# A change to a kernel

A Trainium2 kernel in Tile. Each change is traced through the code before it is run; then its result is given, and at the end why.

## The inputs

From the reference program:

~~~python
kernel_name = 'mk_adj_preln_d1_adj_512_b081c2'
def setup_inputs(seed: int = 0):
    np.random.seed(seed)
    _w = jnp.asarray
    def _rec_inputs():
        import jax
        import jax.numpy as jnp
        _gk = jax.random.key(seed)
        x = 7.22e-05 + 1 * jax.random.normal(jax.random.fold_in(_gk, 1), (128, 64, 512), jnp.float32)
        _w = (1.0 + jnp.arange(64, dtype=jnp.float32)) ** -0.5
        _w = _w / _w.mean()
        _pij = jnp.clip(0.125 * _w[:, None] * _w[None, :], 0.0, 1.0)
        _a = jax.random.uniform(jax.random.fold_in(_gk, 2), (64, 64)) < _pij
        adj = _a.astype(jnp.int32)
        return x, adj
    x, adj = _rec_inputs()
    def _L0_gnn_setup():
        import jax, jax.numpy as jnp
        import numpy as np
        LEAKY_ALPHA = 0.01
        NEG_INF = -1000000000.0
        LN_EPS = 1e-05
        def _gat_heads(x, adj, W, a):
            O = W.shape[-1]
            Wh = jnp.einsum('bnf,hfo->bhno', x, W)
            f1 = jnp.einsum('bhno,ho->bhn', Wh, a[:, :O])
            f2 = jnp.einsum('bhno,ho->bhn', Wh, a[:, O:])
            e = f1[:, :, :, None] + f2[:, :, None, :]
            e = jnp.where(e > 0, e, LEAKY_ALPHA * e)
            e = jnp.where(adj[None, None] > 0, e, NEG_INF)
            attn = jax.nn.softmax(e, axis=-1)
            return jnp.einsum('bhnm,bhmo->bhno', attn, Wh)
        key = jax.random.key(seed)
        ks = jax.random.split(key, 10)
        B, N, F_in, F_hid, H, F_out, D_ff = (8, 2048, 512, 512, 4, 512, 512)
        s = 0.05
        return {'enc_inputs': jax.random.normal(ks[0], (B, N, F_in), jnp.float32), 'adj': jax.random.randint(ks[1], (N, N), 0, 2, jnp.int32), 'W_heads': jax.random.normal(ks[2], (H, F_in, F_hid), jnp.float32) * s, 'a_heads': jax.random.normal(ks[3], (H, 2 * F_hid), jnp.float32) * s, 'W_out': jax.random.normal(ks[4], (H * F_hid, F_out), jnp.float32) * s, 'a_out': jax.random.normal(ks[5], (2 * F_out,), jnp.float32) * s, 'w1': jax.random.normal(ks[6], (F_out, D_ff), jnp.float32) * s, 'b1': jnp.zeros((D_ff,), jnp.float32), 'w2': jax.random.normal(ks[7], (D_ff, F_out), jnp.float32) * s, 'b2': jnp.zeros((F_out,), jnp.float32), 'ln_gamma': jnp.ones((F_out,), jnp.float32), 'ln_beta': jnp.zeros((F_out,), jnp.float32)}
    _L0_gnn_all = _L0_gnn_setup()
    _L0_gnn_in = {k: v for k, v in _L0_gnn_all.items() if k in ('W_heads', 'a_heads', 'W_out', 'a_out', 'w1', 'b1', 'w2', 'b2', 'ln_gamma', 'ln_beta', )}
    del _L0_gnn_all
    return {
        "x": x,
        "adj": adj,
        "L0_gnn_W_heads": _L0_gnn_in["W_heads"],
        "L0_gnn_a_heads": _L0_gnn_in["a_heads"],
        "L0_gnn_W_out": _L0_gnn_in["W_out"],
        "L0_gnn_a_out": _L0_gnn_in["a_out"],
        "L0_gnn_w1": _L0_gnn_in["w1"],
        "L0_gnn_b1": _L0_gnn_in["b1"],
        "L0_gnn_w2": _L0_gnn_in["w2"],
        "L0_gnn_b2": _L0_gnn_in["b2"],
        "L0_gnn_ln_gamma": _L0_gnn_in["ln_gamma"],
        "L0_gnn_ln_beta": _L0_gnn_in["ln_beta"],
    }
~~~

## The kernel

This version passes the check below. Parts that the changes do not touch are left out, as marked.

~~~python
from contextlib import ExitStack
import concourse.bass as bass
import concourse.tile as tile
from concourse import mybir
from concourse.bass import ts
from concourse.masks import make_identity
from concourse._compat import with_exitstack
FP = mybir.dt.float32
AF = mybir.ActivationFunctionType
ALU = mybir.AluOpType
AX = mybir.AxisListType
ALPHA = 0.01
# ... lines 13 to 18 stand in the diff
    tc: tile.TileContext,
    x: bass.AP,
    adj: bass.AP,
    W_heads: bass.AP,
    a_heads: bass.AP,
    W_out: bass.AP,
    a_out: bass.AP,
    w1: bass.AP,
    b1: bass.AP,
    w2: bass.AP,
# ... lines 29 to 32 left out
):
    nc = tc.nc
    P = 128
    B, N, F = x.shape
    H = W_heads.shape[0]
    O = W_heads.shape[2]
    FO = W_out.shape[1]
    DF = w1.shape[1]
    NB = P // N
    KC = F // P
    NT = B * N // P
    G = 4
    NG = NT // G
    Q = O // 2
    T = 2 * P
# ... lines 48 to 54 stand in the diff
    dram = ctx.enter_context(tc.tile_pool(name="dram", bufs=1, space=bass.MemoryType.DRAM))
    ps = ctx.enter_context(tc.tile_pool(name="ps", bufs=6, space=bass.MemoryType.PSUM))
    def bank(name):
        return ps.tile([P, 2, T], FP, tag="mm", name=name)
    def aux(shape, name):
        return ps.tile(shape, FP, tag="aux", name=name, bufs=2)
    ident = const.tile([P, P], FP, name="ident")
    make_identity(nc, ident)
    mhalf = const.tile([P, 1], FP, name="mhalf")
# ... lines 64 to 70 stand in the diff
    ar = wk.tile([2 * H, O], FP, tag="elu", name="ar", bufs=3)
    nc.sync.dma_start(out=ar, in_=a_heads.rearrange("h (r p) -> (h r) p", p=O))
    for t in range(1, G):
        X[t] = load(t)
    ah = wk.tile([2 * H * KC, P], FP, tag="elu", name="ah", bufs=3)
    nc.sync.dma_start(out=ah, in_=a_heads.rearrange("h (r p) -> (h r) p", p=P))
    aj = const.tile([P, N], mybir.dt.int32, name="aj")
    for b in range(NB):
        nc.sync.dma_start(out=aj[ts(b, N), :], in_=adj)
# ... lines 80 to 82 left out
    headrow = const.tile([P, H], FP, name="headrow")
    isf = const.tile([P, 2], FP, name="isf")
    isq = const.tile([P, 2, 2], FP, name="isq")
    wa = const.tile([P, KC, 32], FP, name="wa")
    def masks():
        nc.vector.memset(wa, 0.0)
        id32 = const.tile([P, 32], FP, name="id32")
        nc.vector.tensor_reduce(id32, ident.rearrange("p (j r) -> p r j", r=32), AX.X, ALU.add)
        nc.vector.tensor_add(headrow, id32[:, 0:H], id32[:, H:2 * H])
        nc.vector.tensor_reduce(isf, id32[:, 0:2 * H].rearrange("p (c h) -> p c h", c=2), AX.X, ALU.add)
        for q in range(2):
            par = sm.tile([P, 1], FP, tag="par", name=f"par{q}")
            nc.vector.tensor_reduce(
                par, ident.rearrange("p (a q r) -> p q a r", a=2, q=2)[:, q], AX.XY, ALU.add
            )
            nc.vector.tensor_scalar(isq[:, q], isf, par, None, ALU.mult)
        nc.vector.memset(blkones, 0.0)
        for b in range(NB):
            nc.vector.memset(blkones[ts(b, N), b, :], 1.0)
        nc.vector.tensor_scalar(negm, aj, 0.0, None, ALU.is_gt)
        nc.vector.tensor_scalar(negm, negm, NEG, -NEG, ALU.mult, ALU.add)
        nc.vector.tensor_add(eye, ident[:, 0:N], ident[:, N:2 * N])
    mats = [W_heads[h] for h in range(H)]
    mats += [W_out[h * O:(h + 1) * O, :] for h in range(H)]
    mats += [w1, w2]
    M1, M2 = 2 * H, 2 * H + 1
# ... lines 109 to 117 stand in the diff
        ab = []
        for c in range(2):
            pb = bank(f"pab{m}_{c}").rearrange("p a b -> p (a b)")
            r = 2 * m + c
            nc.tensor.matmul(
                pb, ident[0:2 * H, r:r + 1].to_broadcast([2 * H, P]), ar, start=True, stop=True
            )
            ab.append(pb)
        return ab
    def turn_a():
# ... lines 128 to 140 stand in the diff
                )
    def fold_pe(m, aT):
        pw = aux([P, KC, 2], "pwa")
        for k in range(KC):
            pt = bank(f"pwt{m}_{k}").rearrange("p a b -> p (a b)").rearrange("p (o q) -> p o q", o=KC)
            for o in range(KC):
                nc.tensor.transpose(pt[:, o, :], MT[m][:, k, ts(o, P)], ident)
            wT = wk.tile([P, KC, P], FP, tag="elu", name=f"wT{m}_{k}", bufs=3)
            nc.scalar.copy(wT, pt)
            for o in range(KC):
                nc.tensor.matmul(
                    pw[:, k, :], wT[:, o, :], aT[:, m, :, o],
                    start=(k == 0 and o == 0), stop=(o == KC - 1), skip_group_check=True,
                )
        nc.scalar.copy(wa[:, :, m:m + H + 1:H], pw)
    def weight_sums(m, after=None):
        w = MT.pop(m)
        b11, b12 = w[:, 0:2, 0:Q], w[:, 0:2, Q:O]
        b21, b22 = w[:, 2:4, 0:Q], w[:, 2:4, Q:O]
        tag = stages[m]
        if tag[1] == "t":
            s = [big.tile([P, 2, 2, Q], FP, tag=f"{tag}{i}", name=f"pt{m}_{i}") for i in range(2)]
        else:
            both = big.tile([P, 2, 2, 2, Q], FP, tag=tag, name=f"pt{m}")
            s = [both[:, 0], both[:, 1]]
        first = nc.gpsimd.tensor_tensor(s[0][:, 0], b12, b11, ALU.subtract)
        if after is not None:
            tc.add_manual_dep(
                first.ins, after.ins.name,
                mybir.DependencyInfo(mybir.DependencyClass.Sync, mybir.DependencyReason.DATA),
                reason="the sums do not disturb VectorE before",
            )
# ... lines 173 to 179 stand in the diff
            for p, i in ((5, 0), (6, 1), (7, 2), (4, 3)):
                DIRECT[m, p] = s[i // 2][:, i % 2]
    def piece(m, p):
        if (m, p) in DIRECT:
            return DIRECT.pop((m, p))
        w = ring.tile([P, 2, Q], FP, tag="w", name=f"w{m}_{p}")
        if p in (1, 2, 3):
            r, c = {1: (0, 0), 2: (1, 0), 3: (1, 1)}[p]
            src = mats[m][r * Q:(r + 1) * Q, c * Q:(c + 1) * Q].rearrange("(k p) o -> p k o", p=P)
# ... lines 189 to 194 stand in the diff
    def nothing():
        pass
    def flush_late():
        while late:
            late.pop(0)()
    def run(steps, side=()):
        side, done = list(side), 0
        for i, fn in enumerate(steps):
            fn()
            while done * len(steps) < (i + 1) * len(side):
                side[done]()
                done += 1
    def unit(name, product, post, order):
        own = {1: 1, 2: 1, 5: 5, 3: 5, 6: 6, 7: 6, 4: 6}
        gb, sb = {}, {}
# ... lines 210 to 216 stand in the diff
                post(nm, sb[nm])
            elif p == 2:
                post("c11", gb[1])
            elif p == 7:
                post("c22", gb[6], sb["s5"], gb[1])
            elif p == 3:
                post("c12", gb[5], sb["t"], gb[5])
            else:
                post("c21", gb[6])
        def part(p, i, n):
            def fn():
                if i == 0:
                    subs[p] = product(p)
                    if p == own[p]:
                        gb[p] = bank(f"g{p}_{name}")
                subs[p][i](gb[own[p]], p == own[p] and i == 0)
                if i == n - 1:
                    with tc.high_priority(AHEAD):
                        after(p)
            return fn
        subs = {}
        n = product(None)
        return [part(p, i, n) for p in order for i in range(n)]
    def product_t(m, blocks):
        def product(p):
            def fn(bk, start):
                w, a = piece(m, p), blocks(p)
                for o in range(2):
                    for k in range(2):
                        nc.tensor.matmul(
                            bk[:, o, :], w[:, k, ts(o, P)], a[:, k, :],
                            start=start and o == 0 and k == 0, stop=k == 1, skip_group_check=True,
                        )
            return 1 if p is None else [fn]
        return product
    def product_n(ms, blocks):
        def product(p):
            def part(i):
                def fn(bk, start):
                    w, a = piece(ms[i], p), blocks(p, i)
                    for k in range(2):
                        for j in range(2):
                            nc.tensor.matmul(
                                bk[:, j, :], a[:, k, ts(j, P)], w[:, k, :],
                                start=start and k == 0 and j == 0,
                                stop=i == len(ms) - 1 and k == 1, skip_group_check=True,
                            )
                return fn
            return len(ms) if p is None else [part(i) for i in range(len(ms))]
        return product
    def sums(eng, s1, a11, a12, a22, s2, s3, s4):
        eng.tensor_tensor(s2, s1, a11, ALU.subtract)
        eng.tensor_tensor(s4, a12, s2, ALU.subtract)
        eng.tensor_tensor(s3, a22, s2, ALU.subtract)
    def new_sums(name):
        return [wk.tile([P, 2, T], FP, tag=f"zs{i}", name=f"zs{i}_{name}") for i in (2, 3, 4)]
    def norm_stats(src, tag, t):
        st = sm.tile([P, 6], FP, tag=tag + "st", name=f"{tag}st{t}")
        nc.vector.bn_stats(st, src)
        mv = sm.tile([P, 2], FP, tag=tag + "mv", name=f"{tag}mv{t}")
        nc.vector.bn_aggr(mv, st)
        ve = sm.tile([P, 1], FP, tag=tag + "ve", name=f"{tag}ve{t}")
        nc.vector.tensor_scalar(ve, mv[:, 1:2], EPS, None, ALU.add)
        rstd = sm.tile([P, 1], FP, tag=tag + "rs", name=f"{tag}rs{t}")
        nc.gpsimd.tensor_tensor(rstd, ve, mhalf, ALU.pow)
        return mv[:, 0:1], rstd
    def norm1(t):
        if t not in X:
            X[t] = load(t)
# ... lines 286 to 293 stand in the diff
    LR = {}
    HT = {}
    def transpose_h(t):
        pt = aux([P, KC, P], f"pth{t}")
        for k in range(KC):
            nc.tensor.transpose(pt[:, k, :], HN[t][:, ts(k, P)], ident)
        HT[t] = wk.tile([P, KC, P], FP, tag="hT", name=f"hT{t}", bufs=4)
        nc.scalar.copy(HT[t], pt)
    def project_f(g):
        pf = aux([P, P], f"pf{g}")
        for k in range(KC):
            for j in range(G):
                nc.tensor.matmul(
                    pf[32 * j:32 * j + 32], wa[:, k, :], HT[G * g + j][:, k, :],
                    start=(k == 0), stop=(k == KC - 1), skip_group_check=True,
                )
        L = sm.tile([P, 2, P], FP, tag="L", name=f"L{g}", bufs=1)
        for q in range(2):
            nc.scalar.activation(L[:, q], pf, AF.Identity, bias=isq[:, q, 1:2], scale=isq[:, q, 0:1])
        U = sm.tile([P, P], FP, tag="U", name=f"U{g}", bufs=1)
        nc.vector.tensor_scalar(U, pf, isf[:, 1:2], isf[:, 0:1], ALU.mult, ALU.add)
        R = sm.tile([P, H, P], FP, tag="R", name=f"R{g}", bufs=1)
        eng = nc.vector if g == 0 else nc.gpsimd
        eng.tensor_tensor(
            R, U[:, None, :].to_broadcast([P, H, P]), headrow[:, :, None].to_broadcast([P, H, P]),
            ALU.mult,
        )
        LR[g] = L, R
    def scores1(g):
        L, R = LR.pop(g)
        pe = [aux([P, 2, H * N], f"s1pe{g}_{a}") for a in range(2)]
        for q in range(2):
            for a in range(2):
                for b in range(NB):
                    rows, cols = slice(64 * a, 64 * a + 64), slice(b * N, (b + 1) * N)
                    nc.tensor.matmul(
                        pe[a][cols, q, :].rearrange("p (h m) -> p h m", h=H), L[rows, q, cols],
                        R[rows, :, cols], start=(q == 0), stop=True, skip_group_check=True,
# ... lines 332 to 334 left out
    def softmax(pe, f1, q, tag, t):
        w = "s1" if q == 8 else "s2"
        e = sm.tile([P, q, N], FP, tag=w + "e", name=f"{tag}e{t}", bufs=1)
        mask = negm[:, None, :].to_broadcast([P, q, N])
        if f1 is None:
            nc.vector.tensor_tensor(e, pe, mask, ALU.add)
        else:
            nc.vector.tensor_tensor(e, pe, f1[:, :, None].to_broadcast([P, q, N]), ALU.add)
            nc.vector.tensor_tensor(e, e, mask, ALU.add)
        nc.vector.scalar_tensor_tensor(e, e, ALPHA, e, ALU.mult, ALU.max)
        mx = sm.tile([P, q], FP, tag=w + "mx", name=f"{tag}mx{t}")
        nc.vector.tensor_reduce(mx, e, AX.X, ALU.max)
        nc.vector.tensor_tensor(e, e, mx[:, :, None].to_broadcast([P, q, N]), ALU.subtract)
        nc.scalar.activation(e, e, AF.Exp)
        s = sm.tile([P, q], FP, tag=w + "s", name=f"{tag}s{t}")
        nc.vector.tensor_reduce(s, e, AX.X, ALU.add)
        r = sm.tile([P, q], FP, tag=w + "r", name=f"{tag}r{t}")
        nc.vector.reciprocal(r, s)
        if q == 8:
            A = sm.tile([P, 2, H + 1, N], FP, tag=w + "A", name=f"{tag}A{t}", bufs=1)
            nc.vector.tensor_tensor(
                A[:, :, 0:H], e.rearrange("p (t h) m -> p t h m", h=H),
                r.rearrange("p (t h) -> p t h", h=H)[:, :, :, None].to_broadcast([P, 2, H, N]), ALU.mult,
            )
            LAST["A"] = nc.vector.tensor_copy(A[:, :, H], A[:, :, 0])
            return A
        rb = sm.tile([P, q, NB], FP, tag=w + "rb", name=f"{tag}rb{t}")
        nc.vector.tensor_tensor(
            rb,
            blkones[:, :, 0][:, None, :].to_broadcast([P, q, NB]),
            r[:, :, None].to_broadcast([P, q, NB]),
            ALU.mult,
        )
        A = sm.tile([P, q, NB, N], FP, tag=w + "A", name=f"{tag}A{t}", bufs=1)
        nc.vector.tensor_tensor(
            A,
            e[:, :, None, :].to_broadcast([P, q, NB, N]),
            rb[:, :, :, None].to_broadcast([P, q, NB, N]),
            ALU.mult,
# ... lines 374 to 376 left out
    def attn_weights(p):
        A1[p] = softmax(E1.pop(p), None, 2 * H, "s1", p)
    def transpose_weights(p):
        A = A1.pop(p)
        for j in range(2):
            t = 2 * p + j
            pt = aux([P, NB * H, N], f"s1pt{t}")
            for h in range(H):
                to = pt[:, h:h + H + 2:H + 1] if h + 1 < H else pt[:, h:h + 2]
                nc.tensor.transpose(to, A[:, j, h:h + 2].rearrange("p b m -> p (b m)"), ident)
            AT[t] = big.tile([P, NB, H, N], FP, tag="at", name=f"at{t}", bufs=G)
            nc.scalar.copy(AT[t].rearrange("p b h n -> p (b h) n"), pt)
    def prefetch(t):
        if t < NT:
            X[t] = load(t)
    def stage_a(g):
        if g >= NG:
            return [], [], []
        p, r = 2 * g, 2 * g + 1
# ... lines 396 to 404 stand in the diff
        return (
            [lambda: norms(p), lambda: norms(r)],
            [
                lambda: transposes(p), lambda: transposes(r), nothing, lambda: project_f(g), nothing,
                lambda: (scores1(g), attn_weights(p)), nothing, lambda: attn_weights(r),
            ],
            [nothing, lambda: transpose_weights(p), nothing, nothing, lambda: transpose_weights(r)],
        )
    ZB = {}
    def attend1(g):
        z = {}
        ZB[g] = z
        def task(j, half):
            t = G * g + j
            nm = ("11", "12")[half] if j < 2 else ("S1", "22")[half]
            if nm not in z:
                z[nm] = big.tile([P, H, 2, T], FP, tag="z" + nm, name=f"z{nm}_{g}")
            src, off = (HNS[t], 0) if nm == "S1" else (HN[t], half * T)
            at = AT[t]
            banks = [bank(f"pz{nm}_{t}_{b}") for b in range(NB)]
            for c in range(2):
                for b in range(NB):
                    rows = slice(b * N, (b + 1) * N)
                    nc.tensor.matmul(
                        banks[b][:, c, :].rearrange("p (h n) -> p h n", h=H),
                        src[rows, off + c * P:off + (c + 1) * P],
                        at[rows, b], start=True, stop=True, skip_group_check=True,
                    )
            for b in range(NB):
                n0 = (j % 2) * P + b * N
                dst = z[nm][:, :, :, n0:n0 + N].rearrange("p h c n -> p c h n")
                srcv = banks[b].rearrange("p c (h n) -> p c h n", h=H)
                if b == 0:
                    nc.scalar.copy(dst, srcv)
                else:
                    nc.vector.tensor_copy(dst, srcv)
        return [lambda j=j, half=half: task(j, half) for j in range(G) for half in range(2)]
    H1, ZSUM = {}, {}
    def elu(dst, src, name):
        ex = wk.tile([P, 512], FP, tag="elu", name=f"ex{name}", bufs=3)
        nc.scalar.activation(ex, src, AF.Relu, scale=-1.0)
        nc.scalar.activation(ex, ex, AF.Exp, scale=-1.0)
        nc.vector.scalar_tensor_tensor(dst, ex, -1.0, src, ALU.add, ALU.max)
    def flat(ap):
        return ap.rearrange("p a b -> p (a b)")
    def quadrant(what):
        return int(what[1]) - 1, int(what[2]) - 1
    def z_sums(g, h):
        z = ZB[g]
        ZSUM[h] = new_sums(f"z{g}_{h}")
        eng = nc.vector if (g, h) == (0, 0) else nc.gpsimd
        sums(eng, z["S1"][:, h], z["11"][:, h], z["12"][:, h], z["22"][:, h], *ZSUM[h])
    def project1(g, h):
        z = ZB[g]
        first = (g, h) == (0, 0)
        if h == 0:
            for b in ("11", "12", "S1", "22"):
                tag = "hS" if b == "S1" else "h" + b
                H1[b] = big.tile([P, H, 2, T], FP, tag=tag, name=f"h{b}_{g}")
        sums = {6: 0, 7: 1, 3: 2}
        blk = {1: "11", 2: "12", 4: "22", 5: "S1"}
        def post(what, a, b=None, to=None):
            if what[0] != "c":
                return
            nm = {"c11": "11", "c12": "12", "c21": "S1", "c22": "22"}[what]
            dst = H1[nm][:, h]
            if b is not None:
                nc.vector.tensor_tensor(to, a, b, ALU.add)
                a = to
# ... lines 474 to 479 stand in the diff
        )
        def next_sums():
            if h + 1 < H:
                z_sums(g, h + 1)
        return [
            s[0], lambda: (s[1](), flush_late()), lambda: (s[2](), next_sums()), s[3], s[4],
# ... lines 486 to 502 stand in the diff
            dst = wh[:, 2 * r:2 * r + 2, c * Q:(c + 1) * Q]
            if b is None:
                nc.scalar.copy(dst, a)
            else:
# ... lines 507 to 513 stand in the diff
        if j == 0:
            F2[g] = sm.tile([P, 2, G], FP, tag="f2", name=f"f2_{g}")
        f = F2[g]
# ... lines 517 to 523 stand in the diff
        f = F2[g]
        dg = sm.tile([P, G, N], FP, tag="s2dg", name=f"s2dg{g}", bufs=1)
        nc.vector.tensor_tensor(
            dg, eye[:, None, :].to_broadcast([P, G, N]), f[:, 1][:, :, None].to_broadcast([P, G, N]),
            ALU.mult,
        )
        F2[g] = f, dg
    def softmax2(g):
        f, dg = F2.pop(g)
        pe = aux([P, G, N], f"s2pe{g}")
        nc.tensor.matmul(
            pe.rearrange("p h m -> p (h m)"), blkones.rearrange("p b n -> p (b n)"),
            dg.rearrange("p h m -> p (h m)"), start=True, stop=True,
        )
        A2[g] = softmax(pe, f[:, 0], G, "s2", g)
    def transpose_weights2(g):
        A = A2.pop(g)
        pt = aux([P, G, P], f"s2pt{g}")
        for j in range(G):
            nc.tensor.transpose(pt[:, j, :], A[:, j].rearrange("p b m -> p (b m)"), ident)
        AT2[g] = wk.tile([P, G, P], FP, tag="hT", name=f"at2_{g}", bufs=4)
# ... lines 545 to 551 stand in the diff
        elu(OUT[g][:, j], pa, f"2_{g}_{j}")
    def stage_e(g):
        gap = [lambda: None]
        score = [lambda j=j: scores2(g, j) for j in range(G)]
        attend = [lambda j=j: attend2(g, j) for j in range(G)]
        return (
            gap + score + [lambda: spread2(g)] + gap * 2 + [lambda: softmax2(g)] + gap * 5
            + [lambda: transpose_weights2(g)] + gap * 2 + attend[0:2] + gap + attend[2:4] + gap * 3
        )
    def feed_forward(g):
        o = OUT[g]
        OT, RT = [], []
        def transpose_out(j):
            if j % 2 == 0:
                OT.append(big.tile([P, KC, T], FP, tag=f"ot{j // 2}", name=f"ot{j // 2}_{g}"))
            pt = aux([P, KC, P], f"pto{g}_{j}")
            for k in range(KC):
                nc.tensor.transpose(pt[:, k, :], o[:, j, ts(k, P)], ident)
            nc.scalar.copy(OT[j // 2][:, :, ts(j % 2, P)], pt)
            nc.gpsimd.tensor_tensor(o[:, j], o[:, j], b2s, ALU.add)
            if j == G - 1:
                bl[1] = blocks(OT, f"o{g}")
        def blocks(tt, name):
            s2, s3, s4 = new_sums(name)
            a11, a12 = tt[0][:, 0:2], tt[0][:, 2:4]
            s1, a22 = tt[1][:, 0:2], tt[1][:, 2:4]
            nc.vector.tensor_tensor(s1, s1, a22, ALU.add)
            sums(nc.vector, s1, a11, a12, a22, s2, s3, s4)
            return {1: a11, 2: a12, 3: s4, 4: a22, 5: s1, 6: s2, 7: s3}
        bl = {}
        def post1(what, a, b=None, to=None):
            if what[0] != "c":
                return
            if not RT:
                RT.extend(big.tile([P, KC, T], FP, tag=f"rt{i}", name=f"rt{i}_{g}") for i in range(2))
            r, c = quadrant(what)
            dst = RT[r][:, 2 * c:2 * c + 2]
            if b is not None:
                nc.vector.tensor_tensor(dst, a, b, ALU.add)
                a = dst
            for k in range(2):
                nc.scalar.activation(
                    dst[:, k], a[:, k], AF.Relu, bias=b1s[:, 2 * c + k:2 * c + k + 1]
                )
            if what == "c21":
                bl[2] = blocks(RT, f"r{g}")
        def post2(what, a, b=None, to=None):
            if what == "s1":
                return
            r, c = {"t": (0, 1), "s5": (1, 1)}.get(what) or quadrant(what)
            dst = o[:, 2 * r:2 * r + 2, c * Q:(c + 1) * Q]
            eng = nc.vector if what[0] == "c" else nc.gpsimd
            eng.tensor_tensor(dst, a, dst, ALU.add)
        def finish(j):
            t = G * g + j
            xr = load(t, "xr")
            nc.gpsimd.tensor_tensor(xr, xr, bs, ALU.add)
            y = o[:, j]
            mean, rstd = norm_stats(y, "n2", t)
# ... lines 611 to 618 stand in the diff
        )
    def mix(*lists):
        lists = [l for l in lists if l]
        keyed = [((i + 0.5) / len(l), n, fn) for n, l in enumerate(lists) for i, fn in enumerate(l)]
        return [fn for _, _, fn in sorted(keyed, key=lambda k: k[:2])]
    for m in range(H):
        fetch(m)
    for t in range(G):
        norm1(t)
    masks()
    ab = {m: spread_a(m) for m in (0, 1)}
    aT = turn_a()
    for t in range(G):
# ... lines 632 to 634 left out
    fold_pe(2, aT)
    fold_dve(3, spread_a(3))
    for m in range(H):
# ... lines 638 to 644 left out
    attn = attend1(0)
    for fn in attn[:4]:
        fn()
    head0 = project1(0, 0)
    for fn in head0[:2]:
        fn()
    transpose_weights(1)
    for fn in attn[4:]:
        fn()
    z_sums(0, 0)
    ao = const.tile([P, 2, FO], FP, name="ao")
    b2s = const.tile([P, FO], FP, name="b2s")
    gs = const.tile([P, FO], FP, name="gs")
    bs = const.tile([P, FO], FP, name="bs")
    b1s = const.tile([P, DF // P], FP, name="b1s")
    def load_rows():
        rows = [(ao[:, 0, :], a_out[0:FO]), (ao[:, 1, :], a_out[FO:2 * FO]), (b2s, b2), (gs, gamma), (bs, beta)]
        for dst, src in rows:
            nc.sync.dma_start(out=dst, in_=src[None, :].to_broadcast([P, FO]))
        for d in range(DF // P):
            nc.sync.dma_start(out=b1s[:, d:d + 1], in_=b1[ts(d, P)][:, None])
    def more_sums(m):
        fetch(m)
        weight_sums(m, softmax_end)
    for t in range(G, 2 * G):
        prefetch(t)
# ... lines 671 to 676 stand in the diff
                side.insert(i, lambda m=m: more_sums(m))
        done, n = 0, 6 * H
        for i in range(n):
            if i % 6 == 0:
                steps = head0 if (g, i) == (0, 0) else project1(g, i // 6)
            if (g, i // 2) != (0, 0):
                steps[i % 6]()
            while done * n < (i + 1) * len(side):
                side[done]()
# ... lines 686 to 695 stand in the diff
                *[lambda j=j: attend2(g, j) for j in range(G)], nothing,
            ])
# ... lines 698 to 717 stand in the diff
    run(tr + ff[:6] + last + ff[6:12] + fin[:2] + ff[12:] + fin[2:])
_INS = [
    "x", "adj", "L0_gnn_W_heads", "L0_gnn_a_heads", "L0_gnn_W_out", "L0_gnn_a_out",
    "L0_gnn_w1", "L0_gnn_b1", "L0_gnn_w2", "L0_gnn_b2", "L0_gnn_ln_gamma", "L0_gnn_ln_beta",
]
_OUTS = [((128, 64, 512), "float32")]
def kernel(**inputs):
    import numpy as _np
    import concourse.bacc as _bacc
    import concourse.tile as _tile
# ... lines 728 to 735 left out
    for i, (shape, dtype) in enumerate(_OUTS):
# ... lines 737 to 743 left out
~~~

## The check

Each version is built for the chip and then run in the instruction-level simulator with its race detector on. The run must end, and the outputs must be finite and agree with the reference within bounds. A version can fail by a data race, a semaphore race, a deadlock, NaN or inf, wrong values, a read of memory that it has not written, or a refusal by the build. The simulator fills memory that was never written with NaN and refuses most reads of bytes that still belong to an earlier tile. Tile gives a tile its slot at its first write; tiles of one tag take their slots in the order in which the code first writes them, while other ready work may be reordered; a deadlock over slots is found when the kernel is built.

## Change 1, to the kernel above

~~~diff
--- before.py
+++ after.py
@@ -13,6 +13,7 @@
 NEG = 1.0e30
 EPS = 1e-5
 AHEAD = 150
+DEEP = 3
 @with_exitstack
 def gat_preln_kernel(
     ctx: ExitStack,
@@ -48,7 +49,7 @@
     xf = x.rearrange("b n f -> (b n) f")
     of = out.rearrange("b n f -> (b n) f")
     const = ctx.enter_context(tc.tile_pool(name="const", bufs=1))
-    ring = ctx.enter_context(tc.tile_pool(name="ring", bufs=11))
+    ring = ctx.enter_context(tc.tile_pool(name="ring", bufs=10))
     big = ctx.enter_context(tc.tile_pool(name="big", bufs=1))
     wk = ctx.enter_context(tc.tile_pool(name="wk", bufs=2))
     sm = ctx.enter_context(tc.tile_pool(name="sm", bufs=2))
@@ -64,7 +65,10 @@
     nc.gpsimd.memset(mhalf, -0.5)
     X, HN, HNS, AT = {}, {}, {}, {}
     def load(t, name="x"):
-        tl = wk.tile([P, F], FP, tag="x", name=f"{name}{t}", bufs=4)
+        if name == "x":
+            tl = big.tile([P, F], FP, tag="hn", name=f"hn{t}", bufs=G)
+        else:
+            tl = wk.tile([P, F], FP, tag="x", name=f"{name}{t}", bufs=2)
         nc.sync.dma_start(out=tl, in_=xf[ts(t, P), :])
         return tl
     X[0] = load(0)
@@ -109,9 +113,20 @@
     homes = ("h11", "h22", "h12", "wh2", "out", "wh2", "out", "wh2", "out", "out")
     stages = ("ot", "rt", "out", "hS", "ot", "rt", "ot", "rt", "ot", "rt")
     MT, TC = {}, {}
+    TI = {5: 0, 6: 1, 7: 2, 4: 3}
+    TCO = dram.tile([P, 4, H, 2, Q], FP, name="tco")
+    TQ = {p: dram.tile([P, 4, H, P], FP, name=f"tq{p}") for p in range(1, 8)}
+    WO = W_out.rearrange("(h k p) o -> p h k o", k=KC, p=P)
+    QUAD = {1: (0, 0), 2: (1, 0), 3: (1, 1)}
     DIRECT = {}
+    def products(name):
+        return big.tile([P, 2, 2, 7, P], FP, tag="wh2", name=name)
     def fetch(m):
-        MT[m] = big.tile([P, KC, O], FP, tag=homes[m], name=f"pw{m}")
+        if homes[m] == "wh2":
+            MT[m] = products(f"pw{m}").rearrange("p a b c d -> p (a b c d)")[:, 0:KC * O]
+            MT[m] = MT[m].rearrange("p (k o) -> p k o", k=KC)
+        else:
+            MT[m] = big.tile([P, KC, O], FP, tag=homes[m], name=f"pw{m}")
         queue = nc.scalar if m < H else nc.gpsimd
         queue.dma_start(out=MT[m], in_=mats[m].rearrange("(k p) o -> p k o", p=P))
     def spread_a(m):
@@ -128,13 +143,13 @@
         rows = H * 2 * KC
         pt = aux([P, rows], "pah")
         nc.tensor.transpose(pt, ah, ident[0:rows, 0:rows])
-        aT = wk.tile([P, H, 2, KC], FP, tag="s1", name="aT")
+        aT = wk.tile([P, H, 2, KC], FP, tag="s1", name="aT", bufs=1)
         nc.scalar.copy(aT.rearrange("p h c o -> p (h c o)"), pt)
         return aT
     def fold_dve(m, ab):
         for k in range(KC):
             for c in range(2):
-                junk = wk.tile([P, O], FP, tag="t", name=f"jk{c}_{m}_{k}")
+                junk = wk.tile([P, O], FP, tag="t", name=f"jk{c}_{m}_{k}", bufs=1)
                 nc.vector.scalar_tensor_tensor(
                     junk, MT[m][:, k, :], 1.0, ab[c], ALU.mult, ALU.mult,
                     accum_out=wa[:, k, c * H + m:c * H + m + 1],
@@ -173,7 +188,10 @@
         nc.gpsimd.tensor_tensor(s[0][:, 1], b22, s[0][:, 0], ALU.subtract)
         nc.gpsimd.tensor_tensor(s[1][:, 0], b22, b12, ALU.subtract)
         nc.gpsimd.tensor_tensor(s[1][:, 1], b21, s[0][:, 1], ALU.subtract)
-        TC[m] = [dram.tile([P, 2, 2, Q], FP, name=f"tc{m}_{i}") for i in range(2)]
+        if H <= m < 2 * H:
+            TC[m] = [TCO[:, 2 * i:2 * i + 2, m - H] for i in range(2)]
+        else:
+            TC[m] = [dram.tile([P, 2, 2, Q], FP, name=f"tc{m}_{i}") for i in range(2)]
         for i in range(2):
             nc.gpsimd.dma_start(out=TC[m][i], in_=s[i])
         if m < 2:
@@ -189,6 +207,31 @@
         else:
             i = {5: 0, 6: 1, 7: 2, 4: 3}[p]
             src = TC[m][i // 2][:, i % 2]
+        nc.sync.dma_start(out=w, in_=src)
+        return w
+    def out_block(p, heads):
+        if p in TI:
+            return TCO[:, TI[p], heads]
+        r, c = QUAD[p]
+        return WO[:, heads, 2 * r:2 * r + 2, c * Q:(c + 1) * Q]
+    def block_sums(p, i):
+        heads = slice(2 * i, 2 * i + 2)
+        y = big.tile([P, 2, 2, 2, P], FP, tag=f"ot{i}", name=f"y{p}_{i}")
+        nc.gpsimd.dma_start(out=y.rearrange("p h k c o -> p h k (c o)"), in_=out_block(p, heads))
+        t = big.tile([P, 4, 2, P], FP, tag=f"rt{i}", name=f"ty{p}_{i}")
+        y11, y12, y21, y22 = (y[:, :, k, c] for k in range(2) for c in range(2))
+        nc.gpsimd.tensor_tensor(t[:, 0], y12, y11, ALU.subtract)
+        nc.gpsimd.tensor_tensor(t[:, 1], y22, t[:, 0], ALU.subtract)
+        nc.gpsimd.tensor_tensor(t[:, 2], y22, y12, ALU.subtract)
+        nc.gpsimd.tensor_tensor(t[:, 3], y21, t[:, 1], ALU.subtract)
+        nc.gpsimd.dma_start(out=TQ[p][:, :, heads], in_=t)
+    def small_piece(p, j):
+        w = ring.tile([P, H, P], FP, tag="w", name=f"wq{p}_{j}")
+        if j in TI:
+            src = TQ[p][:, TI[j]]
+        else:
+            k, c = QUAD[j]
+            src = out_block(p, slice(0, H))[:, :, k, c * P:(c + 1) * P]
         nc.sync.dma_start(out=w, in_=src)
         return w
     late = []
@@ -210,7 +253,7 @@
         def after(p):
             if p in (1, 5, 6):
                 nm = {1: "s1", 5: "s5", 6: "t"}[p]
-                sb[nm] = wk.tile([P, 2, T], FP, tag=nm, name=f"{nm}_{name}")
+                sb[nm] = wk.tile([P, 2, T], FP, tag=nm, name=f"{nm}_{name}", bufs=1)
                 if p == 6:
                     nc.vector.tensor_tensor(gb[6], gb[6], sb["s1"], ALU.add)
                 nc.scalar.copy(sb[nm], gb[p])
@@ -286,8 +329,8 @@
         mean, rstd = norm_stats(X[t], "n1", t)
         nb = sm.tile([P, 1], FP, tag="n1nb", name=f"n1nb{t}")
         nc.gpsimd.tensor_scalar(nb, mean, rstd, -1.0, ALU.mult, ALU.mult)
-        HN[t] = big.tile([P, F], FP, tag="hn", name=f"hn{t}", bufs=G)
-        nc.scalar.activation(HN[t], X.pop(t), AF.Relu, bias=nb, scale=rstd)
+        HN[t] = X.pop(t)
+        nc.scalar.activation(HN[t], HN[t], AF.Relu, bias=nb, scale=rstd)
         if t % G >= 2:
             HNS[t] = big.tile([P, T], FP, tag="hns", name=f"hns{t}", bufs=2)
             nc.gpsimd.tensor_tensor(HNS[t], HN[t][:, 0:T], HN[t][:, T:2 * T], ALU.add)
@@ -396,9 +439,6 @@
         def norms(p):
             norm1(2 * p)
             norm1(2 * p + 1)
-            if p >= 2:
-                prefetch(2 * p + 2)
-                prefetch(2 * p + 3)
         def transposes(p):
             transpose_h(2 * p)
             transpose_h(2 * p + 1)
@@ -474,6 +514,10 @@
             elu(flat(dst), flat(a), f"{what}_{g}_{h}")
             if what == "c21":
                 nc.gpsimd.tensor_tensor(dst, dst, H1["22"][:, h], ALU.add)
+            if g >= DEEP and h == H - 1:
+                for n in {"c11": ["11"], "c12": ["12"], "c21": ["S1", "22"]}.get(what, []):
+                    q = H1[n][:, :, :, P:]
+                    nc.gpsimd.tensor_tensor(q[:, :, 0], q[:, :, 0], q[:, :, 1], ALU.add)
         s = unit(
             f"a{g}_{h}", product_t(h, lambda p: ZSUM[h][sums[p]] if p in sums else z[blk[p]][:, h]),
             post, (1, 2, 6, 5, 7, 3, 4) if first else (1, 5, 6, 2, 3, 7, 4),
@@ -486,17 +530,97 @@
             lambda: (s[5](), late.append(s[6])),
         ]
     WH2 = {}
+    SLOT = {1: "11", 2: "12", 3: "12", 4: "22", 5: "S1", 6: "11", 7: "S1"}
+    BEHIND = {1: ("11", "S1", "11"), 5: ("S1", "22", "11"), 2: ("12", "12", "11")}
+    def behind(h1, p):
+        if p in BEHIND:
+            dst, x0, x1 = (h1[n] for n in BEHIND[p])
+            for h in range(H):
+                nc.gpsimd.tensor_tensor(dst[:, h], x0[:, h], x1[:, h], ALU.subtract)
+    def project2_deep(g):
+        h1 = dict(H1)
+        cj = products(f"wh2_{g}")
+        WH2[g] = [cj[:, j // 2, :, 1 + 2 * (j % 2):3 + 2 * (j % 2)] for j in range(G)]
+        outer = (1, 2, 5, 6, 3, 7, 4)
+        halves = ((6, 7, 5), (3, 1, 2, 4))
+        place = {1: (1, 0), 2: (1, 1), 3: (1, 2), 4: (1, 3), 5: (0, 0), 6: (0, 1), 7: (0, 2)}
+        own = {1: 1, 2: 1, 5: 5, 3: 5, 6: 6, 7: 6, 4: 6}
+        gb, QS = {}, {}
+        def quarter_sums(p):
+            x = h1[SLOT[p]]
+            q2, q3, q4 = (
+                wk.tile([P, H, P], FP, tag=f"q{i}", name=f"q{i}_{p}_{g}", bufs=1) for i in (2, 3, 4)
+            )
+            nc.gpsimd.tensor_tensor(q2, x[:, :, 0, P:], x[:, :, 0, :P], ALU.subtract)
+            nc.gpsimd.tensor_tensor(q3, x[:, :, 1, P:], q2, ALU.subtract)
+            nc.gpsimd.tensor_tensor(q4, x[:, :, 1, :P], q2, ALU.subtract)
+            QS[p] = {6: q2, 7: q3, 3: q4}
+        def operand(p, j):
+            if j in (3, 6, 7):
+                return QS[p][j]
+            c, r = {1: (0, 0), 2: (1, 0), 5: (0, 1), 4: (1, 1)}[j]
+            return h1[SLOT[p]][:, :, c, r * P:(r + 1) * P]
+        def after(p, half):
+            n = len(halves[half])
+            bk = gb[own[p], half][:, 0:n]
+            def home(r, c):
+                return cj[:, r, c, 0:4] if half else cj[:, r, c, 4:7]
+            if p == 1:
+                nc.scalar.copy(home(1, 0), bk)
+            elif p == 2:
+                nc.scalar.copy(home(0, 0), bk)
+            elif p == 5:
+                nc.scalar.copy(home(1, 1), bk)
+            elif p == 6:
+                nc.vector.tensor_tensor(bk, bk, home(1, 0), ALU.add)
+                nc.scalar.copy(home(0, 1), bk)
+            elif p == 3:
+                nc.vector.tensor_tensor(home(0, 1), bk, home(0, 1), ALU.add)
+            elif p == 7:
+                nc.vector.tensor_tensor(home(1, 1), bk, home(1, 1), ALU.add)
+            else:
+                nc.scalar.copy(home(1, 0), bk)
+        def inner(r, eng):
+            m = cj[:, r]
+            two = [P, 2, 2, P]
+            eng.tensor_tensor(m[:, :, 1:6:4], m[:, :, 1:6:4], m[:, :, 0:1].to_broadcast(two), ALU.add)
+            eng.tensor_tensor(m[:, :, 6], m[:, :, 6], m[:, :, 5], ALU.add)
+            eng.tensor_tensor(m[:, :, 5], m[:, :, 5], m[:, :, 4], ALU.add)
+            eng.tensor_tensor(m[:, :, 3:5], m[:, :, 3:5], m[:, :, 6:7].to_broadcast(two), ALU.add)
+            eng.tensor_tensor(m[:, :, 2], m[:, :, 2], m[:, :, 5], ALU.add)
+        def part(p, half, j):
+            def fn():
+                first = own[p] == p and j == halves[half][0]
+                if first:
+                    gb[p, half] = ps.tile([P, 4, P], FP, tag="mm", name=f"g{p}_{half}_b{g}")
+                bk = gb[own[p], half]
+                w, x = small_piece(p, j), operand(p, j)
+                for h in range(H):
+                    nc.tensor.matmul(
+                        bk[:, place[j][1]], x[:, h], w[:, h], start=first and h == 0,
+                        stop=h == H - 1, skip_group_check=True,
+                    )
+                if j == halves[half][-1]:
+                    with tc.high_priority(AHEAD):
+                        after(p, half)
+                    if half == 1:
+                        behind(h1, p)
+                        if p == 3:
+                            inner(0, nc.gpsimd)
+                        if p == 4:
+                            inner(1, nc.vector)
+                if j == 3 and p != outer[-1]:
+                    quarter_sums(outer[outer.index(p) + 1])
+            return fn
+        quarter_sums(1)
+        return [part(p, half, j) for p in outer for half in range(2) for j in halves[half]]
     def project2(g):
-        slot = {1: "11", 2: "12", 3: "12", 4: "22", 5: "S1", 6: "11", 7: "S1"}
         h1 = dict(H1)
-        wh = big.tile([P, G, FO], FP, tag="wh2", name=f"wh2_{g}")
-        WH2[g] = wh
+        wh = products(f"wh2_{g}").rearrange("p a b c d -> p (a b c d)")[:, 0:G * FO]
+        wh = wh.rearrange("p (j f) -> p j f", j=G)
+        WH2[g] = [wh[:, j].rearrange("p (c v o) -> p c v o", c=2, v=2) for j in range(G)]
         def post(what, a, b=None, to=None):
-            behind = {"s1": ("11", "S1", "11"), "s5": ("S1", "22", "11"), "c11": ("12", "12", "11")}
-            if what in behind:
-                dst, x0, x1 = (h1[n] for n in behind[what])
-                for h in range(H):
-                    nc.gpsimd.tensor_tensor(dst[:, h], x0[:, h], x1[:, h], ALU.subtract)
+            behind(h1, {"s1": 1, "s5": 5, "c11": 2}.get(what))
             if what[0] != "c":
                 return
             r, c = quadrant(what)
@@ -507,7 +631,7 @@
                 nc.vector.tensor_tensor(dst, a, b, ALU.add)
         ms = [H + h for h in range(H)]
         return unit(
-            f"b{g}", product_n(ms, lambda p, i: h1[slot[p]][:, i]), post, (1, 5, 6, 2, 7, 3, 4)
+            f"b{g}", product_n(ms, lambda p, i: h1[SLOT[p]][:, i]), post, (1, 5, 6, 2, 7, 3, 4)
         )
     A2, AT2, F2, OUT = {}, {}, {}, {}
     def scores2(g, j):
@@ -517,7 +641,8 @@
         for c in range(2):
             junk = wk.tile([P, FO], FP, tag="elu", name=f"jf{g}_{j}_{c}", bufs=3)
             nc.vector.scalar_tensor_tensor(
-                junk, WH2[g][:, j], 1.0, ao[:, c, :], ALU.mult, ALU.mult,
+                junk.rearrange("p (c v o) -> p c v o", c=2, v=2), WH2[g][j], 1.0,
+                ao[:, c, :].rearrange("p (c v o) -> p c v o", c=2, v=2), ALU.mult, ALU.mult,
                 accum_out=f[:, c, j:j + 1],
             )
     def spread2(g):
@@ -545,7 +670,9 @@
         nc.scalar.copy(AT2[g], pt)
     def attend2(g, j):
         pa = aux([P, FO], f"pa2_{g}_{j}")
-        nc.tensor.matmul(pa, AT2[g][:, j, :], WH2[g][:, j, :], start=True, stop=True)
+        nc.tensor.matmul(
+            pa, AT2[g][:, j, :], WH2[g][j].rearrange("p c v o -> p c (v o)"), start=True, stop=True
+        )
         if j == 0:
             tag = "out" if g < NG - 1 else "z11"
             OUT[g] = big.tile([P, G, FO], FP, tag=tag, name=f"o{g}")
@@ -611,8 +738,9 @@
             nc.vector.scalar_tensor_tensor(y, y, mean, gs, ALU.subtract, ALU.mult)
             nc.vector.scalar_tensor_tensor(y, y, rstd, xr, ALU.mult, ALU.add)
             nc.sync.dma_start(out=of[ts(t, P), :], in_=y)
-        f1 = unit(f"c{g}", product_t(M1, lambda p: bl[1][p]), post1, (1, 5, 6, 2, 3, 7, 4))
-        f2 = unit(f"d{g}", product_n([M2], lambda p, i: bl[2][p]), post2, (1, 5, 6, 2, 3, 7, 4))
+        order = (1, 2, 5, 6, 3, 7, 4) if DEEP <= g + 1 < NG else (1, 5, 6, 2, 3, 7, 4)
+        f1 = unit(f"c{g}", product_t(M1, lambda p: bl[1][p]), post1, order)
+        f2 = unit(f"d{g}", product_n([M2], lambda p, i: bl[2][p]), post2, order)
         return (
             [lambda j=j: transpose_out(j) for j in range(G)], f1 + f2,
             [lambda j=j: finish(j) for j in range(G)],
@@ -671,6 +799,11 @@
     for g in range(NG):
         if g >= 1:
             side = stage_e(g - 1)
+            if g <= DEEP:
+                units = [(p, i) for p in (1, 2, 5, 6, 3, 7, 4) for i in range(2)]
+                units = units[len(units) * (g - 1) // DEEP:len(units) * g // DEEP]
+                for n, u in enumerate(units):
+                    side.insert(3 + n * 5, lambda u=u: block_sums(*u))
         else:
             side = sum(stage_a(1), [])
             for i, m in ((5, 4), (9, 5), (12, 6), (17, 7)):
@@ -686,10 +819,16 @@
                 done += 1
         flush_late()
         attn = attend1(g + 1) if g + 1 < NG else []
+        second = project2_deep if g >= DEEP else project2
+        for j in range(len(attn) // 2):
+            def last_half(task=attn[2 * j + 1], t=G * (g + 2) + j):
+                task()
+                prefetch(t)
+            attn[2 * j + 1] = last_half
         norms, scores, turns = stage_a(g + 2)
         tr, ff, fin = feed_forward(g - 1) if g >= 1 else ([], [], [])
         if g == NG - 1:
-            run(project2(g), tr + [nothing] * 6 + ff[:2])
+            run(second(g), tr + [nothing] * 6 + ff[:2])
             run(ff[2:], [
                 lambda: [scores2(g, j) for j in range(G)], lambda: spread2(g), nothing, nothing,
                 lambda: softmax2(g), *[nothing] * 7, lambda: transpose_weights2(g), nothing,
@@ -698,20 +837,17 @@
             continue
         early = [lambda: z_sums(g + 1, 0)]
         first = mix(attn, tr)
-        if g >= 1:
-            first[5:5] = norms[:1]
-            first[10:10] = norms[1:]
         if g == 0:
             def sums_late(m):
                 fetch(m)
                 weight_sums(m, LAST["A"])
-            run(project2(g), first + early + norms + scores + turns + [
+            run(second(g), first + early + norms + scores + turns + [
                 load_rows, lambda: sums_late(M1), lambda: sums_late(M2)
             ])
         else:
-            run(project2(g), first + mix(
+            run(second(g), first + mix(
                 ff[:7] + early + ff[7:12] + fin[:1] + ff[12:13] + fin[1:2] + ff[13:],
-                scores + [nothing] * 8,
+                norms + scores + [nothing] * 7,
             ) + mix(fin[2:], [nothing] + turns + [nothing] * 2))
     last = fin
     tr, ff, fin = feed_forward(NG - 1)
~~~

### Trace

1. Hunks, in order.
- `DEEP = 3`; `ring` goes from 11 to 10 buffers of 2 KiB.
- `load`: x tiles move to tag "hn" (4 buffers); "x" has 2 for `xr`.
- DRAM tiles `TCO`, `TQ`; view `WO`; `products` makes tag "wh2" [P,2,2,7,P]; `fetch` slices it.
- `aT` on tag "s1" and `junk` on tag "t" take `bufs=1`.
- `weight_sums` writes W_out sums into `TCO`.
- New `out_block`, `block_sums` (tags ot, rt), `small_piece` (ring).
- `unit.after`: tags "s1", "s5", "t" go from 2 buffers to `bufs=1`.
- `norm1` normalises in place; `norms` loses its prefetch.
- `project1.post`: quarter sums on `H1` for g >= 3.
- `behind`, `project2_deep`: tags q2, q3, q4 and "mm" banks; `project2` uses views of "wh2".
- `scores2`, `attend2`: 4-D views of WH2.
- `feed_forward`: order depends on g.
- Main loop: `block_sums` as side work, prefetch after `attend1`, `norms` moved.

2. Numbers: NT = 64, G = 4, NG = 16, H = KC = 4, T = Q = 256. Space per partition: ring -2 KiB, x -4, s1/s5/t -6, q2..q4 +6, wh2 8192 to 14336 bytes, +6. The net is 0, so space does not decide.

3. x tiles in "hn": can a load overtake a reader? The prefetch of tile 4(g+2)+j follows the task (j, half 1) of `attend1(g+1)`, the last reader in code of tile 4(g+1)+j. Tiles 4..7 are loaded after `attn[4:]`. `last_half` binds task and t as defaults. Four slots, four live tiles, first writes in ascending order: closed by `attn[2 * j + 1] = last_half`. In-place Relu follows `norm_stats`, and dependencies order it.

4. `TCO`/`TQ`: `TCO[:, 2*i:2*i+2, m-H]` is [P,2,2,Q], the shape of `s[i]`. `block_sums` runs in loops 1..3, (g-1)*14//3 to g*14//3, that is 0–4, 4–9, 9–14: all 14 units are written before or in loop 3's project1 phase, ahead of `project2_deep(3)`. Every `TQ[p]` half has a writer. The load from `WO` has four dimensions on the DRAM side ([128],[2],[2],[256]); the Trainium skill does not say whether a DMA may carry that many, so it counts only as a small risk.

5. Arithmetic of the deep path. The quarter q2 = S1 - a11, q3 = a22 - q2, q4 = a12 - q2 matches `sums`. `project1` puts a21 + a22 in place for all heads at h = 3, after the previous head's late part has been flushed; S1 and 22 wait for c21. After p = 1, `behind` makes 11 into s2; after 5, S1 into s3; after 2, 12 into s4, each before its use in (1,2,5,6,3,7,4). `quarter_sums(next)` never reads a block that the pending `behind` will change: after 1 comes "12", after 2 "S1", after 5 "11". Homes: p6 adds P1, p3 adds U2, p7 adds P5, p4 gives C21. Only the first matmul of a bank has start; the other columns find clear bits and overwrite, as the skill page on PSUM states for matmuls without `first_mm`. These values hold.

6. Banks: deep holds at most 4 of 6 "mm" banks (5 and 6, two halves). `attend1` takes 2 per task; feed_forward with order (1,2,5,6,3,7,4) takes 2, since post1 and post2 never use `to`. Exactly 6 fits.

7. Tags s1, s5, t with one buffer: do two units ever interleave? For g >= 3 `project2_deep` uses none of them. For g = 1 and 2, `second` is still `project2`, a `unit` named b, and its side work contains `ff[:7]`, the unit c of `feed_forward(g-1)`. Both write the three tags. The positions decide.

8. Loop g = 1. Unit b: `product(None)` is 4, so 28 steps in order (1,5,6,2,7,3,4): s1_b after step 3, s5_b after step 7, t_b after step 11, p7 at 16–19, p3 at 20–23. Side: `mix(attn, tr)` is 12 entries; the middle mix is 17 + 17 = 34 (list one 7+1+5+1+1+1+1, list two 2+8+7); the tail is 2 + 8 = 10. Total 56, so `run` does two entries per step. Equal keys put list one first, so ff[k] is side index 12 + 2k, run after step 6 + k.

9. Unit c has order (1,5,6,2,3,7,4), since `DEEP <= g + 1 < NG` is false for feed_forward(0). s1_c comes after step 6, s5_c after step 7's own work, t_c after step 8. The code order of first writes is therefore s1_b, s1_c; s5_b, s5_c; t_c, t_b.

10. s1 alone: s1_c waits until s1_b is released by step 11's `gb[6] += sb["s1"]`. That add needs only b's matmuls, and six banks hold both units' 1, 5 and 6. Ready work can pass the blocked copy, so this wait alone ends.

11. s5 and t together. t_b is second in tag "t", so `nc.scalar.copy` into t_b waits for t_c's release. t_c's last reader is `post("c12", gb[5], sb["t"], gb[5])` of unit c, after c's p3 matmuls, which accumulate into gb[5] of c (`own` 3 is 5). Those must follow the copy of that bank into s5_c, which reads the value before p3. s5_c waits for s5_b's release. s5_b's last reader is b's `post("c22", gb[6], sb["s5"], gb[1])`, after b's p7 matmuls. p7 accumulates into gb[6] of b, so it must follow the copy of that bank into t_b.

12. The chain closes: t_b waits for t_c's release, that for p3 of c, that for s5_c, that for s5_b's release, that for p7 of b, that for t_b. Could reordering break it? Each link is a data order in one bank or the sole slot of a tag; `high_priority` removes neither. With the earlier two buffers t_b and s5_c had their own slots, which is what the change takes away.

13. Remaining: `scores2` and `attend2` views have matching counts in both forms, since `[P,2,2,P]` flattens to 512 columns in either stride. `fetch` takes 2048 of 3584 elements. No fault is found there.

14. Weighing: the slot cycle at g = 1 does not depend on timing and would be met when the build allocates slots, before any simulation. The four-dimensional load is the only other doubt, an unproven refusal. The forecast is a deadlock.

Verdict before the run: it deadlocks (chance of passing: 7 in 100).

### Result

The version deadlocked.

~~~text
DeadlockException: Deadlock detected!
Tile xr2_2507 (needed by I-2508, InstDMACopy from kernel.py::72) is waiting for a slot of tag 'x' of pool 'wk' (bufs=2); all of that tag's slots are held by xr0_2434, xr1_2467.
Tile y5_1_2688 (needed by I-2689, InstDMACopy from kernel.py::220) is waiting for a slot of tag 'ot1' of pool 'big' (bufs=1); all of that tag's slots are held by ot1_0_2011.
Tile hn16_3037 (needed by I-3038, InstDMACopy from kernel.py::72) is waiting for a slot of tag 'hn' of pool 'big' (bufs=4); all of that tag's slots are held by hn12_1957, hn13_1988, hn14_2035, hn15_2073.
Tile s5_c0_2131 (needed by I-2132, InstTensorCopy from kernel.py::259) is waiting for a slot of tag 's5' of pool 'wk' (bufs=1); all of that tag's slots are held by s5_b1_2118.
Tile t_b1_2241 (needed by I-2243, InstTensorCopy from kernel.py::259) is waiting for a slot of tag 't' of pool 'wk' (bufs=1); all of that tag's slots are held by t_c0_2173.
Tile y6_0_2771 (needed by I-2772, InstDMACopy from kernel.py::220) is waiting for a slot of tag 'ot0' of pool 'big' (bufs=1); all of that tag's slots are held by y5_0_2629.
Tile ty5_0_2631 (needed by I-2632, InstTensorTensor from kernel.py::223) is waiting for a slot of tag 'rt0' of pool 'big' (bufs=1); all of that tag's slots are held by rt0_0_2202.
Tile w4_3_2448 (needed by I-2449, InstDMACopy from kernel.py::210) is waiting for a slot of tag 'w' of pool 'ring' (bufs=10); all of that tag's slots are held by w4_7_2384, w5_7_2401, w6_7_2414, w7_7_2427, w8_3_2226, w8_4_2283, w9_2_2407, w9_3_2420, w9_5_2361, w9_6_2391.
If the tiles on a line above must be live at the same time, raise bufs= for their tag or give some of them another tag.
  line 875, in kernel: with _tile.TileContext(nc) as tc:
~~~

## Trying a fix

Steps 9 to 12 found it: `s5_c0` waits for `s5_b1`, and `t_b1` for `t_c0`, one buffer each. Unit b needs sum slots apart from unit c's; `q2`, `q3` and `q4`, equally large and unused until `project2_deep(3)`, supply them.

~~~diff
--- before.py
+++ after.py
@@ -254,5 +254,6 @@
             if p in (1, 5, 6):
                 nm = {1: "s1", 5: "s5", 6: "t"}[p]
-                sb[nm] = wk.tile([P, 2, T], FP, tag=nm, name=f"{nm}_{name}", bufs=1)
+                slot = {"s1": "q2", "s5": "q3", "t": "q4"}[nm] if name[0] == "b" else nm
+                sb[nm] = wk.tile([P, 2, T], FP, tag=slot, name=f"{nm}_{name}", bufs=1)
                 if p == 6:
                     nc.vector.tensor_tensor(gb[6], gb[6], sb["s1"], ALU.add)
~~~

Units b0 to b2 then share no sum slot with c or d, which follow one another. Their last readers precede `quarter_sums(1)` of loop 3 in code, so the handover of `q2` to `q4` closes no cycle. Both shapes take 2 KiB, so space is unchanged. Banks b 3 plus c 3 fill exactly six. The other tags in the message look like followers; the unrun values of the deep path are the remaining risk. Chance of passing: 77 in 100.

The patched version was refused by the build.

~~~text
ValueError: Unable to balance aps with more than 3 dims for APs y1_0_1557 and in_L0_gnn_W_out_dram with shapes [128, 4, 1, 256] and [128, 2, 2, 256]; aps [[1024, 128], [256, 4], [1, 1], [1, 256]] and [[512, 128], [262144, 2], [65536, 2], [1, 256]]
  Generated at kernel.py:220
  line 876, in kernel: with _tile.TileContext(nc) as tc:
~~~

### A second try, on top of the first

The deadlock is gone, so its cause and patch held; a second fault that it hid now shows, the doubt of step 4. The refusal, at line 220, is the load of `y1_0` in `block_sums`. The tile folds heads and chunks into one dimension, 4 runs 256 apart. The `W_out` side cannot: it takes 2 of 4 chunks, so chunks lie 65536 elements apart and heads 262144, not 2 x 65536. Partition, head, chunk and column make four dimensions, and the limit is 3. The new `out=y.rearrange(...)` line set it off. A repair must load one head per DMA, three dimensions. The other new transfers stay within three: `TQ` stores fold to 4 x 256, each `TCO` store to 2 x 512, and `small_piece` fixes one chunk.

~~~diff
--- before.py
+++ after.py
@@ -218,5 +218,8 @@
         heads = slice(2 * i, 2 * i + 2)
         y = big.tile([P, 2, 2, 2, P], FP, tag=f"ot{i}", name=f"y{p}_{i}")
-        nc.gpsimd.dma_start(out=y.rearrange("p h k c o -> p h k (c o)"), in_=out_block(p, heads))
+        for n in range(2):
+            nc.gpsimd.dma_start(
+                out=y[:, n].rearrange("p k c o -> p k (c o)"), in_=out_block(p, 2 * i + n)
+            )
         t = big.tile([P, 4, 2, P], FP, tag=f"rt{i}", name=f"ty{p}_{i}")
         y11, y12, y21, y22 = (y[:, :, k, c] for k in range(2) for c in range(2))
~~~

Each load becomes [128, 2, 256] on both sides, from `WO` and from `TCO` alike, so the limit of 3 holds. The two loads fill disjoint halves of `y`, and the subtractions, which read both, wait for both. Slots, tags and space stay as they are; 14 more DMAs are issued. The values of `project2_deep` and a race are still unrun, and another refusal could follow, but recounting the blocks finds none. Chance of passing: 80 in 100.

The patched version passed the check.

The run confirms both patches together: the slot cycle is gone, the loads of `block_sums` are accepted, and the deep path's values agree; the patched version was not run on a chip. Together they cure both faults and keep the change, including `bufs=1` on "s1", "s5" and "t". The first gives up one freedom: the first tiles in `q2` to `q4` of loop 3 wait for unit b2's sums. The "must" of the second try is too strict: one chunk of two heads per DMA would also leave three dimensions.

## Why change 1 failed

The rule for the deadlock comes from the message and the code: a tile waits until the holder of its tag's slot is released, and a holder is released only after its last access, here its last reader. Two tags of one slot each, taken by two interleaved units in opposite order, therefore close a ring when each unit can release the slot that it holds only after it has got the other; "s1" and "t" are taken in opposite order too, but the release of `s1_b` does not need `t_b`, so that pair alone closes none. In the kernel before the change these tags took the pool's two buffers, which kept the units apart.

The rule for the refusal comes from the second message: a DMA's two sides must balance in at most 3 dimensions. Dimensions fold only where one step continues the next, so a side that folds does not help one that cannot. The kernel before the change loaded `W_out` one head's matrix at a time, which left no head dimension in the transfer.

On a chip. The build stops while the instructions are being ordered, so no program exists and nothing reaches a chip.

The trace in hindsight. Steps 9 to 12 decided the deadlock, and they hold: the order of first writes and the cycle match the message. Step 4 saw the second fault but called it only a small risk, and step 14 an unproven refusal; the build refused that load once the slots were cured, and the patched version splits it by head.

To carry over. When a tag is cut to one buffer, list the units that run interleaved and write it, and follow each holder's last reader: two tags taken in opposite order by two units can close a cycle. Count the dimensions of each new DMA on both sides after folding as well; a build that stops over slots can hide a refusal.
